# Transformer layer: normalisation, multi-head attention and a routed mixture of eight experts

A Trainium2 kernel in raw Bass, and a series of changes to it. Each change is traced through the code, then its result is given.

The kernel normalises the tokens and projects V, then runs attention over eight head pairs and four sequences, and finally adds the outputs of eight experts. Attention is a walk over 32 units, `u = 4 * pair + b`, in which every engine runs its own `unit` function and `par` alternates the buffers. The tensor engine writes scores to PSUM banks 0 to 3, projections and the scores for the maximum to banks 4 and 5, attention values to bank 6 (`o_psum`), and softmax sums and output shares to bank 7 (`den_psum`). The scalar engine takes exponents and copies PSUM out, the vector engine reduces maxima and inverts sums, gpsimd adds probabilities and shares, and the sync engine moves rows by DMA. Within the walk, counted semaphores order the engines, and most counts are linear in `u`.

## The inputs

The reference program's inputs, by name, type and shape:

~~~text
L0_attn_h: float32 [4, 512, 128]
L0_attn_Wq: float32 [128, 1024]
L0_attn_Wk: float32 [128, 1024]
L0_attn_Wv: float32 [128, 1024]
L0_attn_Wo: float32 [1024, 128]
L0_attn_gamma: float32 [128]
L0_attn_beta: float32 [128]
L0_ffn_router_w: float32 [8, 128]
L0_ffn_gate_w: float32 [8, 128, 256]
L0_ffn_gate_b: float32 [8, 256]
L0_ffn_up_w: float32 [8, 128, 256]
L0_ffn_up_b: float32 [8, 256]
L0_ffn_down_w: float32 [8, 256, 128]
L0_ffn_down_b: float32 [8, 128]
~~~

## The kernel

This version passes the check below. Parts that the changes do not touch are left out, as marked.

~~~python
from contextlib import ExitStack
import concourse.bass as bass
from concourse import mybir
ALU = mybir.AluOpType
ACT = mybir.ActivationFunctionType
AX = mybir.AxisListType
F32 = mybir.dt.float32
F32R = mybir.dt.float32r
P = 128
B, S, D = 4, 512, 128
T = B * S
NT = T // P
TB = S // P
DH = 64
NP = 8
E = 8
F = 256
NF = F // P
EPS = 1e-5
SCALE = DH ** -0.5
def layer_kernel(nc: bass.Bass, x, wq, wk, wv, wo, gamma, beta, router_w,
                 gate_w, gate_b, up_w, up_b, down_w, down_b, out):
    xr = x.rearrange("b (t p) d -> p (b t) d", p=P)
    outr = out.rearrange("b (t p) d -> p (b t) d", p=P)
    with ExitStack() as ctx:
        def sb(stack, name, shape, dt=F32):
            return stack.enter_context(nc.sbuf_tensor(name, shape, dt))
        def sem(name):
            return ctx.enter_context(nc.semaphore(name))
# ... lines 30 to 40 left out
        psum = ctx.enter_context(nc.psum_tensor("psum", [P, 8, 512], F32))
# ... lines 42 to 45 left out
def prepare_phase(nc, ctx, sb, sem, psum, ident, ones, x_in, xn, xt_hi, xt_lo, gb, logit, biast,
                  down_bias, small, xr, wq, wk, wv, wo, gamma, beta, router_w, gate_b, up_b, down_b):
    with ExitStack() as att:
# ... lines 49 to 75 left out
        with ExitStack() as prep:
# ... lines 77 to 89 left out
            def _(sp):
                for b in range(B):
                    sp.dma_start(x_in[:, TB * b:TB * b + TB, :], xr[:, TB * b:TB * b + TB, :])\
                      .then_inc(x_loaded[b], 16)
                sp.dma_start(wv_in[:, :], wv).then_inc(wv_loaded, 16)
                sp.dma_start(wqk[:, 0, :], wq).then_inc(weights_loaded, 16)
                sp.dma_start(wqk[:, 1, :], wk).then_inc(weights_loaded, 16)
                sp.dma_start(wo_sb[:, :, :], wo.rearrange("(n f) d -> f n d", f=P)).then_inc(weights_loaded, 16)
            @block.gpsimd
            def _(pool):
                pool.memset(ident[:, :], 0.0).then_inc(const_made, 1)
                pool.memset(ones[:, :], 1.0).then_inc(const_made, 1)
                pool.wait_ge(const_made, 2)
                pool.affine_select(out=ident[:, :], in_=ident[:, :], compare_op=ALU.not_equal, fill=1.0,
                                   base=0, pattern=[[-1, P]], channel_multiplier=1).then_inc(const_made, 1)
                pool.wait_ge(wv_loaded, 16)
                pool.tensor_copy(wv_hi[:, :], wv_in[:, :]).then_inc(wv_split, 1)
                pool.wait_ge(wv_split, 1)
                pool.tensor_tensor(wv_lo[:, :], wv_in[:, :], wv_hi[:, :].bitcast(F32), ALU.subtract)\
                    .then_inc(wv_split, 1)
            @block.scalar
            def _(act):
                act.dma_start(rows[0:E * NF, 0, :], gate_b.rearrange("e (c p) -> (e c) p", p=P))\
                   .then_inc(rows_loaded, 16)
                act.dma_start(rows[E * NF:2 * E * NF, 0, :], up_b.rearrange("e (c p) -> (e c) p", p=P))\
                   .then_inc(rows_loaded, 16)
                act.dma_start(router_rows, router_w).then_inc(rows_loaded, 16)
                act.dma_start(grow[:, 0, :], gamma.rearrange("(a n) -> a n", a=1)).then_inc(rows_loaded, 16)
                act.dma_start(grow[:, 1, :], beta.rearrange("(a n) -> a n", a=1)).then_inc(rows_loaded, 16)
                act.dma_start(down_bias[:, :], down_b).then_inc(rows_loaded, 16)
                for b in range(B):
                    act.wait_ge(var_ready, b + 1)
                    act.activation(small[:, 1, TB * b:TB * b + TB], small[:, 0, TB * b:TB * b + TB], ACT.Sqrt)\
                       .then_inc(root_ready, 1)
                for b in range(B):
                    act.wait_ge(xt_turned, b + 1)
                    act.activation(xt_hi[:, S * b:S * b + S], psum[:, bank_x + b, :], ACT.Copy)\
                       .then_inc(xt_hi_ready, 1)
                    act.activation(xt[:, S * b:S * b + S], psum[:, bank_x + b, :], ACT.Copy)\
                       .then_inc(xt_copied, 1)
                for t in range(NT):
                    act.wait_ge(v_ready, 2 * t + 1)
                    act.activation(v_all[:, t, 0:512], psum[:, bank_v + 2 * (t % 2), :], ACT.Copy)\
                       .then_inc(v_kept_act, 1)
            @block.vector
            def _(dve):
                step = 0
                for b in range(B):
                    g = slice(TB * b, TB * b + TB)
                    dve.wait_ge(x_loaded[b], 16)
                    for t in range(TB * b, TB * b + TB):
                        dve.bn_stats(stats[:, t, :], x_in[:, t, :]).then_inc(stat_step, 1)
                    step += TB
                    dve.wait_ge(stat_step, step)
                    for t in range(TB * b, TB * b + TB):
                        dve.bn_aggr(mv[:, t, :], stats[:, t, :]).then_inc(stat_step, 1)
                    step += TB
                    dve.wait_ge(stat_step, step)
                    dve.tensor_scalar(small[:, 0, g], mv[:, g, 1], EPS, None, ALU.add).then_inc(var_ready, 1)
                for b in range(B):
                    g = slice(TB * b, TB * b + TB)
                    dve.wait_ge(root_ready, b + 1)
                    step = reciprocal_root(dve, small, g, stat_step, step)
                    for t in range(TB * b, TB * b + TB):
                        dve.tensor_scalar(xn[:, t, :], x_in[:, t, :], mv[:, t, 0:1], small[:, 2, t:t + 1],
                                          ALU.subtract, ALU.mult).then_inc(xn_ready, 1)
                dve.wait_ge(weights_loaded, 48)
                dve.tensor_copy(wqk_hi[:, :, :], wqk[:, :, 0:P]).then_inc(w_split, 1)
                dve.wait_ge(w_split, 1)
                dve.tensor_tensor(wqk_lo[:, :, :], wqk[:, :, 0:P], wqk_hi[:, :, :].bitcast(F32), ALU.subtract)\
                   .then_inc(w_split, 1)
                for b in range(B):
                    dve.wait_ge(xt_hi_ready, b + 1)
                    dve.wait_ge(xt_copied, b + 1)
                    dve.tensor_tensor(xt_lo[:, S * b:S * b + S], psum[:, bank_x + b, :],
                                      xt_hi[:, S * b:S * b + S].bitcast(F32), ALU.subtract)\
                       .then_inc(xt_lo_ready, 1)
                dve.wait_ge(rows_turned, 1)
                dve.tensor_copy(biast[:, :, :].rearrange("p a n -> p (a n)"), psum[:, bank_x, 0:2 * E * NF])\
                   .then_inc(rows_kept, 1)
                dve.tensor_copy(rwt[:, :], psum[:, bank_x, 64:64 + E]).then_inc(rows_kept, 1)
                dve.tensor_copy(gb[:, :, :].rearrange("p a n -> p (a n)"), psum[:, bank_x, 128:128 + 2 * D])\
                   .then_inc(rows_kept, 1)
                for t in range(NT):
                    dve.wait_ge(v_ready, 2 * t + 2)
                    dve.tensor_copy(v_all[:, t, 512:1024], psum[:, bank_v + 1 + 2 * (t % 2), :])\
                       .then_inc(v_kept_dve, 1)
                dve.wait_ge(logits_ready, 1)
                dve.tensor_copy(logit[:, :, :].rearrange("p t e -> p (t e)"), psum[:, bank_x, 0:NT * E])\
                   .then_inc(logits_kept, 1)
            @block.tensor
            def _(pe):
                pe.wait_ge(const_made, 3)
                for b in range(B):
                    for k in range(TB):
                        pe.wait_ge(xn_ready, TB * b + k + 1)
                        mm = pe.transpose(psum[:, bank_x + b, P * k:P * k + P], xn[:, TB * b + k, :], ident[:, :])
                    mm.then_inc(xt_turned, 1)
                pe.wait_ge(rows_loaded, 96)
                pe.wait_ge(xt_lo_ready, 1)
                n = 2 * E * NF
                pe.transpose(psum[:, bank_x, 0:n], bias_rows, ident[0:n, 0:n])
                pe.transpose(psum[:, bank_x, 64:64 + E], router_rows, ident[0:E, 0:E])
                for a in range(2):
                    mm = pe.matmul(psum[:, bank_x, 128 + D * a:128 + D * a + D], ones[0:1, :], grow[:, a, :],
                                   start=True, stop=True)
                mm.then_inc(rows_turned, 1)
                pe.wait_ge(wv_split, 2)
                for t in range(NT):
                    pe.wait_ge(xt_lo_ready, t // TB + 1)
                    for half in range(2):
                        if t >= 2:
                            pe.wait_ge((v_kept_act, v_kept_dve)[half], t - 1)
                        bank = psum[:, bank_v + half + 2 * (t % 2), :]
                        cols, tok = slice(512 * half, 512 * half + 512), slice(P * t, P * t + P)
                        pe.matmul(bank, xt_hi[:, tok], wv_hi[:, cols], start=True, stop=False)
                        pe.matmul(bank, xt_hi[:, tok], wv_lo[:, cols], start=False, stop=False)
                        pe.matmul(bank, xt_lo[:, tok], wv_hi[:, cols], start=False, stop=True).then_inc(v_ready, 1)
                pe.wait_ge(rows_kept, 3)
                for t in range(NT):
                    mm = pe.matmul(psum[:, bank_x, E * t:E * t + E], xt[:, P * t:P * t + P], rwt[:, :],
                                   start=True, stop=True)
                mm.then_inc(logits_ready, 1)
        attention_phase(nc, att, sb, sem, psum, ident, ones, xn, xt_hi, xt_lo, wqk, wo_sb, v_all,
                        wqk_hi, wqk_lo, w_split)
def reciprocal_root(dve, small, g, stat_step, step):
    dve.reciprocal(small[:, 2, g], small[:, 1, g]).then_inc(stat_step, 1)
    dve.wait_ge(stat_step, step + 1)
    dve.tensor_tensor(small[:, 3, g], small[:, 2, g], small[:, 2, g], ALU.mult).then_inc(stat_step, 1)
    dve.wait_ge(stat_step, step + 2)
    dve.tensor_tensor(small[:, 3, g], small[:, 3, g], small[:, 0, g], ALU.mult).then_inc(stat_step, 1)
    dve.wait_ge(stat_step, step + 3)
    dve.tensor_scalar(small[:, 3, g], small[:, 3, g], -0.5, 1.5, ALU.mult, ALU.add).then_inc(stat_step, 1)
    dve.wait_ge(stat_step, step + 4)
    dve.tensor_tensor(small[:, 2, g], small[:, 2, g], small[:, 3, g], ALU.mult).then_inc(stat_step, 1)
    dve.wait_ge(stat_step, step + 5)
    return step + 5
def attention_phase(nc, att, sb, sem, psum, ident, ones, xn, xt_hi, xt_lo, wqk, wo_sb, v_all,
                    wqk_hi, wqk_lo, w_split):
    k_stack = sb(att, "k_stack", [P, 2, 2, S], F32R)
    q_stack = sb(att, "q_stack", [P, 2, 2, S], F32R)
    k_ones = sb(att, "k_ones", [DH + 2, 2, 2, S], F32R)
    q_max = sb(att, "q_max", [DH + 2, 2, 2, S], F32R)
    v_pair = sb(att, "v_pair", [P, 2, TB, P])
    probs = sb(att, "probs", [P, 2, TB, 2, S])
    psums = sb(att, "psums", [P, 3, 2, S])
    o_norm = sb(att, "o_norm", [P, S])
    inv_den = sb(att, "inv_den", [P, S])
    guess = sb(att, "guess", [P, S])
    o_raw = sb(att, "o_raw", [P, 2, S])
    share = sb(att, "share", [P, S])
    q_top = sb(att, "q_top", [P, 2, 2 * TB])
    neg = sb(att, "neg", [2 * TB, 2, 2, P], F32R)
    sc_bank, mx_bank = 0, 4
    q_bank, k_bank = mx_bank, mx_bank + 1
    o_psum = psum[:, 6, :]
    den_psum = psum[:, 7, :]
    turned = psum[0:2 * TB, q_bank, 0:P]
    ones_set = sem("ones_set")
    qk_ready = sem("qk_ready")
    hi_ready = sem("hi_ready")
    copied = [sem(f"copied{par}") for par in range(2)]
    o_copied = sem("o_copied")
    lo_ready = sem("lo_ready")
    top_scores = sem("top_scores")
    top_ready = sem("top_ready")
    top_turned = sem("top_turned")
    neg_ready = sem("neg_ready")
    max_rows = sem("max_rows")
    scores_ready = sem("scores_ready")
    probs_ready = sem("probs_ready")
    v_copied = [sem(f"v_copied{par}") for par in range(2)]
    part_sums = sem("part_sums")
    sums_ready = sem("sums_ready")
    pv_done = sem("pv_done")
    den_ready = sem("den_ready")
    log_ready = sem("log_ready")
    guess_ready = sem("guess_ready")
    inv_ready = sem("inv_ready")
    o_ready = sem("o_ready")
    wo_ready = sem("wo_ready")
    share_copied = sem("share_copied")
    added = sem("added")
    LAST = NP * B - 1
    def after(pair, b, n):
        return not isinstance(pair, int) or 4 * pair + b >= n
    def walk(eng, unit):
        for b in range(B):
            unit(0, b, 2)
        with eng.Fori(1, NP - 1) as pair:
            for b in range(B):
                unit(pair, b, 2)
        for b in range(B):
            unit(NP - 1, b, min(2, B - 1 - b))
    def following(pair, b, by=1):
        return (pair, b + by) if b + by < B else (pair + 1, b + by - B)
    def preceding(pair, b, by=1):
        return (pair, b - by) if b >= by else (pair - 1, b - by + B)
    with ExitStack() as run:
        block = run.enter_context(nc.Block())
        @block.tensor
        def _(pe):
            def project(pair, b):
                u, tok = 4 * pair + b, slice(S * b, S * b + S)
                pe.wait_ge(w_split, 2 * (pair + 1))
                for which, bank in ((1, k_bank), (0, q_bank)):
                    o = psum[:, bank, :]
                    if which == 0 and after(pair, b, 2):
                        pe.wait_ge(neg_ready, 2 * u)
                    elif which == 0 and after(pair, b, 1):
                        pe.wait_ge(neg_ready, 2)
                    pe.matmul(o, wqk_hi[:, which, :], xt_hi[:, tok], start=True, stop=False)
                    pe.matmul(o, wqk_lo[:, which, :], xt_hi[:, tok], start=False, stop=False)
                    pe.matmul(o, wqk_hi[:, which, :], xt_lo[:, tok], start=False, stop=True).then_inc(qk_ready, 1)
            def scores_for_max(pair, b, js):
                u, par = 4 * pair + b, b % 2
                for j in js:
                    h, qt = j // TB, j % TB
                    if j == 0:
                        pe.wait_ge(lo_ready, 4 * u + 4)
                    if j >= 2:
                        pe.wait_ge(top_ready, 8 * u + j - 1)
                    pe.matmul(psum[:, mx_bank + j % 2, :], q_stack[0:DH, par, h, P * qt:P * qt + P],
                              k_ones[0:DH, par, h, :], start=True, stop=True).then_inc(top_scores, 1)
            def turn_max(pair, b):
                u, par = 4 * pair + b, b % 2
                pe.wait_ge(top_ready, 8 * u + 8)
                pe.transpose(turned, q_top[:, par, :], ident[:, :]).then_inc(top_turned, 1)
            def scores_stacked(u, par, kt):
                for h in range(2):
                    pe.matmul(psum[:, sc_bank + 2 * (kt % 2) + h, :], k_stack[:, par, h, P * kt:P * kt + P],
                              q_stack[:, par, h, :], start=True, stop=False)
            def scores_rest(u, par, kt):
                for h in range(2):
                    mm = pe.matmul(psum[:, sc_bank + 2 * (kt % 2) + h, :], k_ones[:, par, h, P * kt:P * kt + P],
                                   q_max[:, par, h, :], start=False, stop=True)
                mm.then_inc(scores_ready, 1)
            def values(u, par, kt):
                for h in range(2):
                    mm = pe.matmul(o_psum[DH * h:DH * h + DH, :], v_pair[:, par, kt, DH * h:DH * h + DH],
                                   probs[:, par, kt, h, :], start=(kt == 0), stop=(kt == TB - 1))
                if kt == TB - 1:
                    mm.then_inc(pv_done, 1)
            def denominators(u, u_par, first=False):
                pe.wait_ge(sums_ready, u + 1)
                if not first:
                    pe.wait_ge(share_copied, u)
                for h in range(2):
                    mm = pe.matmul(den_psum[DH * h:DH * h + DH, :], ones[:, 0:DH], psums[:, u_par, h, :],
                                   start=True, stop=True)
                mm.then_inc(den_ready, 1)
            def output_share(pair, b):
                u, par = 4 * pair + b, b % 2
                pe.wait_ge(o_ready, u + 1)
                for t in range(TB):
                    mm = pe.matmul(den_psum[:, P * t:P * t + P], o_norm[:, P * t:P * t + P],
                                   wo_sb[:, pair, :], start=True, stop=True)
                mm.then_inc(wo_ready, 1)
            def unit(pair, b, left):
                u, par = 4 * pair + b, b % 2
                pe.wait_ge(copied[par], 16 * (u - par) + 32)
                scores_stacked(u, par, 0)
                scores_stacked(u, par, 1)
                if after(pair, b, 2):
                    output_share(*preceding(pair, b, 2))
                if left:
                    scores_for_max(*following(pair, b), range(0, 2))
                pe.wait_ge(max_rows, 32 * u + 32)
                scores_rest(u, par, 0)
                scores_rest(u, par, 1)
                if left:
                    scores_for_max(*following(pair, b), range(2, 4))
                pe.wait_ge(probs_ready, 4 * u + 1)
                scores_stacked(u, par, 2)
                scores_rest(u, par, 2)
                if left:
                    scores_for_max(*following(pair, b), range(4, 6))
                if after(pair, b, 1):
                    denominators(u - 1, 1 - par, not after(pair, b, 2))
                pe.wait_ge(v_copied[par], 8 * (u - par) + 16)
                if after(pair, b, 1):
                    pe.wait_ge(o_copied, u)
                values(u, par, 0)
                if left:
                    scores_for_max(*following(pair, b), range(6, 8))
                pe.wait_ge(probs_ready, 4 * u + 2)
                scores_stacked(u, par, 3)
                scores_rest(u, par, 3)
                values(u, par, 1)
                if left:
                    turn_max(*following(pair, b))
                for kt in range(2, TB):
                    pe.wait_ge(probs_ready, 4 * u + kt + 1)
                    values(u, par, kt)
                if left > 1:
                    project(*following(pair, b, 2))
            project(0, 0)
            scores_for_max(0, 0, range(8))
            turn_max(0, 0)
            project(0, 1)
            walk(pe, unit)
            output_share(NP - 1, B - 2)
            denominators(LAST, 1)
            output_share(NP - 1, B - 1)
        @block.scalar
        def _(act):
            def upper(pair, b):
                u, par = 4 * pair + b, b % 2
                act.wait_ge(qk_ready, 2 * u + 1)
                for h in range(2):
                    act.activation(k_ones[0:DH, par, h, :], psum[DH * h:DH * h + DH, k_bank, :], ACT.Copy)\
                       .then_inc(hi_ready, 1)
                act.wait_ge(qk_ready, 2 * u + 2)
                for h in range(2):
                    act.activation(q_stack[0:DH, par, h, :], psum[DH * h:DH * h + DH, q_bank, :], ACT.Copy)\
                       .then_inc(hi_ready, 1)
            def copy_output(u, par):
                act.wait_ge(pv_done, u + 1)
                act.activation(o_raw[:, par, :], o_psum, ACT.Copy).then_inc(o_copied, 1)
            def guess_inverse(u):
                act.wait_ge(den_ready, u + 1)
                act.activation(guess[:, :], den_psum, ACT.Ln).then_inc(log_ready, 1)
                act.wait_ge(log_ready, u + 1)
                act.activation(guess[:, :], guess[:, :], ACT.Exp, scale=-1.0).then_inc(guess_ready, 1)
            def copy_share(u, first):
                act.wait_ge(wo_ready, u + 1)
                if not first:
                    act.wait_ge(added, u)
                act.activation(share[:, :], den_psum, ACT.Copy).then_inc(share_copied, 1)
            def exponent(u, par, kt):
                act.wait_ge(scores_ready, 4 * u + kt + 1)
                act.activation(probs[:, par, kt, :, :], psum[:, sc_bank + 2 * (kt % 2):sc_bank + 2 * (kt % 2) + 2, :],
                               ACT.Exp, scale=SCALE).then_inc(probs_ready, 1)
            def unit(pair, b, left):
                u, par = 4 * pair + b, b % 2
                if after(pair, b, 2):
                    copy_share(u - 2, not after(pair, b, 3))
                    act.wait_ge(pv_done, u - 1)
                    act.wait_ge(sums_ready, u - 1)
                for kt in range(3):
                    exponent(u, par, kt)
                if after(pair, b, 1):
                    guess_inverse(u - 1)
                exponent(u, par, 3)
                copy_output(u, par)
                if left > 1:
                    upper(*following(pair, b, 2))
            act.preload_act_table_set("natural_log_exp_and_others")
            upper(0, 0)
            upper(0, 1)
            walk(act, unit)
            copy_share(LAST - 1, False)
            guess_inverse(LAST)
            copy_share(LAST, False)
        @block.vector
        def _(dve):
            def lower(pair, b):
                u, par = 4 * pair + b, b % 2
                dve.wait_ge(hi_ready, 4 * u + 2)
                for h in range(2):
                    dve.tensor_tensor(k_stack[DH:P, par, h, :], psum[DH * h:DH * h + DH, k_bank, :],
                                      k_ones[0:DH, par, h, :].bitcast(F32), ALU.subtract).then_inc(lo_ready, 1)
                dve.wait_ge(hi_ready, 4 * u + 4)
                for h in range(2):
                    dve.tensor_tensor(q_max[0:DH, par, h, :], psum[DH * h:DH * h + DH, q_bank, :],
                                      q_stack[0:DH, par, h, :].bitcast(F32), ALU.subtract).then_inc(lo_ready, 1)
            def maxima(pair, b, js):
                u, par = 4 * pair + b, b % 2
                for j in js:
                    dve.wait_ge(top_scores, 8 * u + j + 1)
                    dve.tensor_reduce(q_top[:, par, j:j + 1], psum[:, mx_bank + j % 2, :], AX.X, ALU.max)\
                       .then_inc(top_ready, 1)
            def negate(pair, b):
                u, par = 4 * pair + b, b % 2
                dve.wait_ge(top_turned, u + 1)
                dve.tensor_scalar(neg[:, par, 0, :], turned, -1.0, None, ALU.mult).then_inc(neg_ready, 1)
                dve.wait_ge(neg_ready, 2 * u + 1)
                dve.scalar_tensor_tensor(out=neg[:, par, 1, :], in0=turned, scalar=-1.0,
                                         in1=neg[:, par, 0, :].bitcast(F32), op0=ALU.mult, op1=ALU.subtract)\
                   .then_inc(neg_ready, 1)
            def invert(u):
                dve.wait_ge(guess_ready, u + 1)
                dve.tensor_tensor(inv_den[:, :], den_psum, guess[:, :], ALU.mult).then_inc(inv_ready, 1)
                dve.wait_ge(inv_ready, 2 * u + 1)
                dve.scalar_tensor_tensor(out=inv_den[:, :], in0=inv_den[:, :], scalar=2.0, in1=guess[:, :],
                                         op0=ALU.subtract, op1=ALU.mult).then_inc(inv_ready, 1)
            def split_weights(pair, u):
                dve.wait_ge(qk_ready, 2 * u + 2)
                src = wqk[:, :, bass.ds(pair * P, P)]
                dve.tensor_copy(wqk_hi[:, :, :], src).then_inc(w_split, 1)
                dve.wait_ge(w_split, 2 * pair + 1)
                dve.tensor_tensor(wqk_lo[:, :, :], src, wqk_hi[:, :, :].bitcast(F32), ALU.subtract)\
                   .then_inc(w_split, 1)
            def unit(pair, b, left):
                u = 4 * pair + b
                if left:
                    maxima(*following(pair, b), range(8))
                    negate(*following(pair, b))
                if after(pair, b, 1):
                    invert(u - 1)
                if left > 1:
                    lower(*following(pair, b, 2))
                if b == 1 and not (isinstance(pair, int) and pair == NP - 1):
                    split_weights(pair + 1, u + 2)
            dve.memset(k_ones[DH:DH + 2, :, :, :].rearrange("r a h s -> r (a h s)").bitcast(F32), 1.0)\
               .then_inc(ones_set, 1)
            lower(0, 0)
            maxima(0, 0, range(8))
            dve.wait_ge(ones_set, 1)
            negate(0, 0)
            lower(0, 1)
            walk(dve, unit)
            invert(LAST)
        @block.gpsimd
        def _(pool):
            def normalise(u, par):
                pool.wait_ge(o_copied, u + 1)
                pool.wait_ge(inv_ready, 2 * u + 2)
                pool.tensor_tensor(o_norm[:, :], o_raw[:, par, :], inv_den[:, :], ALU.mult).then_inc(o_ready, 1)
            def add_share(u, b, first):
                pool.wait_ge(share_copied, u + 1)
                if not first:
                    pool.wait_ge(added, u)
                total = xn[:, TB * b:TB * b + TB, :].rearrange("p t d -> p (t d)")
                pool.tensor_tensor(total, total, share[:, :], ALU.subtract).then_inc(added, 1)
            def unit(pair, b, left):
                u, par = 4 * pair + b, b % 2
                if after(pair, b, 2):
                    add_share(u - 2, (b + 2) % B, not after(pair, b, 3))
                pool.wait_ge(probs_ready, 4 * u + 2)
                if after(pair, b, 1):
                    pool.wait_ge(sums_ready, u)
                pool.tensor_tensor(psums[:, par, :, :], probs[:, par, 0, :, :], probs[:, par, 1, :, :], ALU.add)\
                    .then_inc(part_sums, 1)
                pool.wait_ge(probs_ready, 4 * u + 4)
                pool.tensor_tensor(psums[:, 2, :, :], probs[:, par, 2, :, :], probs[:, par, 3, :, :], ALU.add)\
                    .then_inc(part_sums, 1)
                if after(pair, b, 1):
                    normalise(u - 1, 1 - par)
                pool.wait_ge(part_sums, 2 * u + 2)
                pool.tensor_tensor(psums[:, par, :, :], psums[:, par, :, :], psums[:, 2, :, :], ALU.add)\
                    .then_inc(sums_ready, 1)
            walk(pool, unit)
            add_share(LAST - 1, B - 2, False)
            normalise(LAST, 1)
            add_share(LAST, B - 1, False)
        @block.sync
        def _(sp):
            def move_max(pair, b):
                u, par = 4 * pair + b, b % 2
                for part in range(2):
                    sp.wait_ge(neg_ready, 2 * u + part + 1)
                    row = q_max[DH + part:DH + part + 1, par, :, :].rearrange("r h (t q) -> r (h t) q", q=P)
                    sp.dma_start(row.bitcast(F32), neg[:, par, part, :].bitcast(F32)).then_inc(max_rows, 16)
            def copy_upper(pair, b):
                u, par = 4 * pair + b, b % 2
                sp.wait_ge(hi_ready, 4 * u + 2)
                sp.dma_start(k_stack[0:DH, par, :, :].bitcast(F32), k_ones[0:DH, par, :, :].bitcast(F32))\
                  .then_inc(copied[par], 16)
                sp.wait_ge(hi_ready, 4 * u + 4)
                sp.dma_start(q_stack[DH:P, par, :, :].bitcast(F32), q_stack[0:DH, par, :, :].bitcast(F32))\
                  .then_inc(copied[par], 16)
            def copy_v(pair, b):
                sp.dma_start(v_pair[:, b % 2, :, :], v_all[:, TB * b:TB * b + TB, bass.ds(pair * P, P)])\
                  .then_inc(v_copied[b % 2], 16)
            def unit(pair, b, left):
                if left and after(pair, b, 1):
                    sp.wait_ge(pv_done, 4 * pair + b)
                    copy_v(*following(pair, b))
                if left:
                    move_max(*following(pair, b))
                if left > 1:
                    copy_upper(*following(pair, b, 2))
            copy_upper(0, 0)
            copy_v(0, 0)
            copy_v(0, 1)
            move_max(0, 0)
            copy_upper(0, 1)
            walk(sp, unit)
def experts_phase(nc, sb, sem, psum, ident, ones, x_in, xn, xt_hi, xt_lo, gb, logit, biast, down_bias,
                  small, gate_w, up_w, down_w, outr):
    with ExitStack() as st:
# ... lines 572 to 609 left out
        def experts(eng, expert):
            with eng.Fori(0, E // 2) as twice:
                for par in range(2):
                    expert(2 * twice + par, par)
        @block.sync
        def _(sp):
            def expert(e, par):
                sp.dma_start(w_in[:, par, 0, :], gate_w[bass.ds(e, 1), :, :].rearrange("e d f -> d (e f)"))\
                  .then_inc(w_loaded[par], 16)
                sp.dma_start(w_in[:, par, 1, :], up_w[bass.ds(e, 1), :, :].rearrange("e d f -> d (e f)"))\
                  .then_inc(w_loaded[par], 16)
                sp.dma_start(wd[:, par, :, :], down_w[bass.ds(e, 1), :, :].rearrange("e (c p) d -> p (e c) d", p=P))\
                  .then_inc(w_loaded[par], 16)
            expert(0, 0)
            expert(1, 1)
            with sp.Fori(1, E // 2) as twice:
                for par in range(2):
                    e = 2 * twice + par
                    sp.wait_ge(w_parted, 2 * e - 2)
                    sp.wait_ge(down_ready, 4 * e - 4)
                    expert(e, par)
            for b in range(B):
                sp.wait_ge(out_ready, b + 1)
                sp.dma_start(outr[:, TB * b:TB * b + TB, :], norm[:, TB * b:TB * b + TB, :]).then_inc(stored, 16)
            sp.wait_ge(stored, 16 * B)
        @block.gpsimd
        def _(pool):
            def split(twice, par, first):
                e = 2 * twice + par
                pool.wait_ge(w_loaded[par], 48 * twice + 48)
                if not first:
                    pool.wait_ge(gate_ready, 8 * e - 8)
                pool.tensor_tensor(w_hi[:, par, :, :], w_in[:, par, :, :],
                                   ones[:, 0:1].unsqueeze(2).to_broadcast([P, 2, F]), ALU.mult)\
                    .then_inc(w_parted, 1)
                pool.wait_ge(w_parted, 2 * e + 1)
                pool.tensor_tensor(w_lo[:, par, :, :], w_in[:, par, :, :], w_hi[:, par, :, :].bitcast(F32),
                                   ALU.subtract).then_inc(w_parted, 1)
            split(0, 0, True)
            split(0, 1, True)
            with pool.Fori(1, E // 2) as twice:
                for par in range(2):
                    split(twice, par, False)
        @block.tensor
        def _(pe):
            def gate_up(e, par, blk, c, first):
                step = 8 * e + 2 * blk + c
                if first and blk == 0:
                    pass
                else:
                    pe.wait_ge(hid_ready, step - 1)
                tok, f = slice(S * blk, S * blk + S), slice(P * c, P * c + P)
                for which in range(2):
                    o = psum[:, gate_bank + 2 * c + which, :]
                    pe.matmul(o, w_hi[:, par, which, f], xt_hi[:, tok], start=True, stop=False)
                    pe.matmul(o, w_lo[:, par, which, f], xt_hi[:, tok], start=False, stop=False)
                    mm = pe.matmul(o, w_hi[:, par, which, f], xt_lo[:, tok], start=False, stop=True)
                mm.then_inc(gate_ready, 1)
            def down(e, par, blk, first):
                n = 4 * e + blk
                pe.wait_ge(hid_ready, 2 * n + 2)
                if not (first and blk < 2):
                    pe.wait_ge(y_added, 4 * n - 4)
                for t in range(TB):
                    for c in range(NF):
                        mm = pe.matmul(psum[:, down_bank + blk % 2, P * t:P * t + P],
                                       hid[:, blk % 2, c, P * t:P * t + P], wd[:, par, c, :],
                                       start=(c == 0), stop=(c == NF - 1))
                mm.then_inc(down_ready, 1)
            def expert(e, par, first):
                pe.wait_ge(w_parted, 2 * e + 2)
                for blk in range(B):
                    for c in range(NF):
                        gate_up(e, par, blk, c, first)
                    if blk:
                        down(e, par, blk - 1, first)
                    elif not first:
                        down(e - 1, 1 - par, B - 1, False)
            expert(0, 0, True)
            pe.wait_ge(prob_ready, 1)
            for b in range(B):
                bank = 6 + b % 2
                if b >= 2:
                    pe.wait_ge(probt_kept, b - 1)
                for k in range(TB):
                    mm = pe.transpose(psum[0:E, bank, P * k:P * k + P], prob[:, TB * b + k, :], ident[:, :])
                mm.then_inc(probt_turned, 1)
            for b in range(B):
                bank = 6 + b % 2
                pe.wait_ge(probt_kept, B)
                if b >= 2:
                    pe.wait_ge(bias_kept, b - 1)
                for k in range(TB):
                    t = TB * b + k
                    mm = pe.matmul(psum[:, bank, P * k:P * k + P], probt[:, P * t:P * t + P], down_bias[:, :],
                                   start=True, stop=True)
                mm.then_inc(bias_ready, 1)
            expert(1, 1, False)
            with pe.Fori(1, E // 2) as twice:
                for par in range(2):
                    expert(2 * twice + par, par, False)
            down(E - 1, 1, B - 1, False)
        @block.scalar
        def _(act):
            act.wait_ge(base_var, 1)
            act.activation(small[:, 1, :], small[:, 0, :], ACT.Sqrt).then_inc(base_root, 1)
            act.wait_ge(shifted, 1)
            act.activation(prob[:, :, :], logit[:, :, :], ACT.Exp).then_inc(exp_ready, 1)
            def expert(e, par):
                act.wait_ge(bias_set, e + 1)
                for blk in range(B):
                    for c in range(NF):
                        step = 8 * e + 2 * blk + c
                        act.wait_ge(gate_ready, step + 1)
                        if not (isinstance(e, int) and e == 0 and blk == 0):
                            act.wait_ge(hid_ready, step - 1)
                        act.activation(gated[:, c, :], psum[:, gate_bank + 2 * c, :], ACT.Silu,
                                       bias=bias_now[:, par, 0, c:c + 1])\
                           .then_inc(silu_ready, 1)
            expert(0, 0)
            expert(1, 1)
            with act.Fori(1, E // 2) as twice:
                for par in range(2):
                    expert(2 * twice + par, par)
        @block.vector
        def _(dve):
# ... lines 736 to 802 left out
            def set_bias(e, par):
                if not isinstance(e, int) or e:
                    dve.wait_ge(silu_ready, 8 * e)
                dve.tensor_scalar(bias_now[:, par, :, :], biast[:, :, bass.ds(NF * e, NF)], 0.0, None, ALU.add)\
                   .then_inc(bias_set, 1)
                dve.wait_ge(bias_set, e + 1)
            def multiply(e, par, blk, c):
                step = 8 * e + 2 * blk + c
                dve.wait_ge(silu_ready, step + 1)
                if not (isinstance(e, int) and e == 0 and blk < 2):
                    dve.wait_ge(down_ready, 4 * e + blk - 1)
                dve.scalar_tensor_tensor(out=hid[:, blk % 2, c, :], in0=psum[:, gate_bank + 2 * c + 1, :],
                                         scalar=bias_now[:, par, 1, c:c + 1], in1=gated[:, c, :], op0=ALU.add, op1=ALU.mult)\
                   .then_inc(hid_ready, 1)
            def add_expert(e, blk, zero=False):
                n = 4 * e + blk
                dve.wait_ge(down_ready, n + 1)
                for k in range(TB):
                    t = TB * blk + k
                    if not zero:
                        dve.wait_ge(y_added, 4 * n + k - 15)
                    dve.scalar_tensor_tensor(out=y[:, t, :], in0=psum[:, down_bank + blk % 2, P * k:P * k + P],
                                             scalar=prob[:, t, bass.ds(e, 1)], in1=y[:, t, :],
                                             op0=ALU.mult, op1=ALU.add).then_inc(y_added, 1)
            def expert(e, par, first):
                set_bias(e, par)
                for blk in range(B):
                    for c in range(NF):
                        multiply(e, par, blk, c)
                    if blk:
                        add_expert(e, blk - 1, first)
                    elif not first:
                        add_expert(e - 1, B - 1, isinstance(e, int) and e == 1)
            set_bias(0, 0)
            for blk in range(2):
# ... lines 838 to 850 left out
            for b in range(B):
                dve.wait_ge(bias_ready, b + 1)
                part = norm[:, TB * b:TB * b + TB, :].rearrange("p t d -> p (t d)")
                dve.tensor_tensor(part, psum[:, 6 + b % 2, :], part, ALU.add).then_inc(bias_kept, 1)
            expert(1, 1, False)
            with dve.Fori(1, E // 2) as twice:
                for par in range(2):
                    expert(2 * twice + par, par, False)
            add_expert(E - 1, B - 1)
            dve.wait_ge(bias_kept, B)
# ... lines 861 to 864 left out
_INS = ['L0_attn_h', 'L0_attn_Wq', 'L0_attn_Wk', 'L0_attn_Wv', 'L0_attn_Wo', 'L0_attn_gamma', 'L0_attn_beta',
        'L0_ffn_router_w', 'L0_ffn_gate_w', 'L0_ffn_gate_b', 'L0_ffn_up_w', 'L0_ffn_up_b', 'L0_ffn_down_w',
        'L0_ffn_down_b']
_OUTS = [((4, 512, 128), 'float32')]
def kernel(**inputs):
# ... lines 870 to 872 left out
    from concourse.bass_utils import run_bass_kernel_spmd as _run
    nc = _bacc.Bacc("TRN2", target_bir_lowering=False, num_devices=1)
    arrays, args = {}, []
    for name in _INS:
        a = _np.ascontiguousarray(inputs[name])
        arrays[f"in_{name}_dram"] = a
        args.append(nc.dram_tensor(f"in_{name}_dram", a.shape, _mybir.dt.from_np(a.dtype), kind="ExternalInput").ap())
    for i, (shape, dtype) in enumerate(_OUTS):
        dt = _mybir.dt.from_np(_np.dtype(dtype))
        args.append(nc.dram_tensor(f"out_{i}_dram", shape, dt, kind="ExternalOutput").ap())
# ... lines 883 to 887 left out
~~~

## The check

Each version is built for the chip and then run in the instruction-level simulator with its race detector on. The run must end, and the outputs must be finite and agree with the reference within bounds. A version can fail by a data race (a PSUM bank conflict among them), a semaphore race, a deadlock, NaN or inf, wrong values, a read of memory that it has not written, or a refusal by the build. The simulator fills memory that was never written with NaN and refuses most reads of bytes that still belong to an earlier tile.

## Change 1, to the kernel above

~~~diff
--- before.py
+++ after.py
@@ -357,8 +357,14 @@
                 pe.wait_ge(max_rows, 32 * u + 32)
                 scores_rest(u, par, 0)
                 scores_rest(u, par, 1)
+                if after(pair, b, 1):
+                    pe.wait_ge(o_copied, u)
+                if after(pair, b, 2):
+                    output_share(*preceding(pair, b, 2))
+                if after(pair, b, 1):
+                    denominators(u - 1, 1 - par)
                 if left:
-                    scores_for_max(*following(pair, b), range(2, 4))
+                    scores_for_max(*following(pair, b), range(0, 2))
                 pe.wait_ge(probs_ready, 4 * u + 1)
                 scores_stacked(u, par, 2)
                 scores_rest(u, par, 2)
~~~

The change inserts a wait on `o_copied` and calls to `output_share` and `denominators` after the first two `scores_rest` calls, and gives the next `scores_for_max` call `range(0, 2)`. Two things are to be checked: whether each unit issues `scores_for_max` once for every `j` that `maxima` reduces, and whether `wo_ready` and `den_ready` rise as `copy_share` and `guess_inverse` count them.

In `unit(0, 0)` `left` is 2, so `scores_for_max` for u = 1 runs with `range(0, 2)`, `range(0, 2)` again, `range(4, 6)` and `range(6, 8)`. That gives eight increments of `top_scores`, but j = 0 and 1 come twice and j = 2 and 3 never. `maxima` reduces j = 0 once `top_scores` reaches 8 + 0 + 1 = 9, which the first j = 0 matmul supplies, and reads bank 4.

The second j = 0 matmul writes bank 4 too. Its only wait, `lo_ready` at 8, was met for the first one, and the `top_ready` wait applies only to `j >= 2`. The `max_rows` wait in between counts rows of unit 0. Nothing holds this write behind the reduction, and both cover partitions 0 to 127. The Trainium skill's PSUM page calls such a pair a hardware collision that corrupts the read.

From unit 1 `denominators` is called twice for `u - 1`, and from unit 2 `output_share` for `u - 2`. `den_ready` and `wo_ready` then rise by two where `guess_inverse` and `copy_share` count one. Unit 0 takes neither guard, so bank 4 is met first.

Verdict: it fails with a data race.

Result: the version failed with a data race.

~~~text
PsumBankConflict: PSUM bank conflict (core 0): DVE READ(psum) and the earlier PE WRITE(psum) both use PSUM bank 4, partitions 0-31, and nothing orders them: the earlier instruction is PE instruction #164 and engine DVE is only synchronized with PE instructions through #158. Two engines may not access one 2048-byte PSUM bank within the same 32-partition quadrant at the same time, reads included and whether or not their bytes overlap (here partitions 0-127 on PE and 0-127 on DVE): the bank is one single-ported RAM per partition and the hardware does not arbitrate. On trn2 the NEFF runs to completion and NRT reports TRAINIUM_NC_ERROR_TYPE_PSUM_COLLISION (NRT_EXEC_COMPLETED_WITH_ERR, code 1004), a colliding read can return corrupted data and a colliding Activation or DVE write is mostly dropped; measured for every pairing of a PE write, an Activation read or write and a DVE read or write in one block, clean across quadrants and across banks. Order the two with a semaphore wait, or put them on different banks. (neuron-cc's scheduler fences such pairs, in a pass concourse does not run; Tile serializes the accesses to each PSUM bank.)
[cut]
~~~

## Change 2, to the kernel above

~~~diff
--- before.py
+++ after.py
@@ -445,12 +445,12 @@
         def _(dve):
             def lower(pair, b):
                 u, par = 4 * pair + b, b % 2
-                dve.wait_ge(hi_ready, 4 * u + 2)
                 for h in range(2):
+                    dve.wait_ge(hi_ready, 4 * u + h + 1)
                     dve.tensor_tensor(k_stack[DH:P, par, h, :], psum[DH * h:DH * h + DH, k_bank, :],
                                       k_ones[0:DH, par, h, :].bitcast(F32), ALU.subtract).then_inc(lo_ready, 1)
-                dve.wait_ge(hi_ready, 4 * u + 4)
                 for h in range(2):
+                    dve.wait_ge(hi_ready, 4 * u + h + 3)
                     dve.tensor_tensor(q_max[0:DH, par, h, :], psum[DH * h:DH * h + DH, q_bank, :],
                                       q_stack[0:DH, par, h, :].bitcast(F32), ALU.subtract).then_inc(lo_ready, 1)
             def maxima(pair, b, js):
~~~

The change replaces the two waits on `hi_ready` in `lower` with one wait before each of its four subtractions. Two things are to be checked: whether each `hi_ready` count implies that the half of `k_ones` or `q_stack` read next is written, and whether the vector and scalar engines, when both read `k_bank` or `q_bank`, stay in different partition quadrants.

`upper` issues four activations per unit on the scalar queue, each with `.then_inc(hi_ready, 1)`: K half 0, K half 1, Q half 0, Q half 1. The queue is strict FIFO and no other printed line raises `hi_ready`, so counts 4u + 1 to 4u + 4 mean those four halves in that order. `lower` waits for `4 * u + h + 1` before it reads `k_ones[0:DH, par, h, :]`, and for `4 * u + h + 3` before it reads `q_stack[0:DH, par, h, :]`. Each count covers the half read next.

At 4u + 1 the vector engine reads `k_bank` on partitions 0 to 63 while the scalar engine can be reading the same bank on 64 to 127. Those are quadrants 0 and 1 against 2 and 3, and the Trainium skill's PSUM page lets two engines use different quadrants of one bank together. At 4u + 2 the scalar engine has left bank 5 for bank 4. At 4u + 3 the Q halves split the same way. `lo_ready` still rises four times, so `scores_for_max` reuses the banks only after all four subtractions.

Verdict: it passes the check.

Result: the version passed the check.

## Change 3, to the kernel above

~~~diff
--- before.py
+++ after.py
@@ -330,10 +330,8 @@
                                    probs[:, par, kt, h, :], start=(kt == 0), stop=(kt == TB - 1))
                 if kt == TB - 1:
                     mm.then_inc(pv_done, 1)
-            def denominators(u, u_par, first=False):
+            def denominators(u, u_par):
                 pe.wait_ge(sums_ready, u + 1)
-                if not first:
-                    pe.wait_ge(share_copied, u)
                 for h in range(2):
                     mm = pe.matmul(den_psum[DH * h:DH * h + DH, :], ones[:, 0:DH], psums[:, u_par, h, :],
                                    start=True, stop=True)
@@ -342,7 +340,7 @@
                 u, par = 4 * pair + b, b % 2
                 pe.wait_ge(o_ready, u + 1)
                 for t in range(TB):
-                    mm = pe.matmul(den_psum[:, P * t:P * t + P], o_norm[:, P * t:P * t + P],
+                    mm = pe.matmul(o_psum[:, P * t:P * t + P], o_norm[:, P * t:P * t + P],
                                    wo_sb[:, pair, :], start=True, stop=True)
                 mm.then_inc(wo_ready, 1)
             def unit(pair, b, left):
@@ -350,37 +348,42 @@
                 pe.wait_ge(copied[par], 16 * (u - par) + 32)
                 scores_stacked(u, par, 0)
                 scores_stacked(u, par, 1)
-                if after(pair, b, 2):
-                    output_share(*preceding(pair, b, 2))
-                if left:
-                    scores_for_max(*following(pair, b), range(0, 2))
                 pe.wait_ge(max_rows, 32 * u + 32)
                 scores_rest(u, par, 0)
                 scores_rest(u, par, 1)
+                if after(pair, b, 1):
+                    pe.wait_ge(o_copied, u)
+                if after(pair, b, 2):
+                    output_share(*preceding(pair, b, 2))
+                if after(pair, b, 1):
+                    denominators(u - 1, 1 - par)
                 if left:
-                    scores_for_max(*following(pair, b), range(2, 4))
+                    scores_for_max(*following(pair, b), range(0, 2))
                 pe.wait_ge(probs_ready, 4 * u + 1)
                 scores_stacked(u, par, 2)
                 scores_rest(u, par, 2)
                 if left:
-                    scores_for_max(*following(pair, b), range(4, 6))
-                if after(pair, b, 1):
-                    denominators(u - 1, 1 - par, not after(pair, b, 2))
-                pe.wait_ge(v_copied[par], 8 * (u - par) + 16)
-                if after(pair, b, 1):
-                    pe.wait_ge(o_copied, u)
-                values(u, par, 0)
-                if left:
-                    scores_for_max(*following(pair, b), range(6, 8))
+                    scores_for_max(*following(pair, b), range(2, 3))
                 pe.wait_ge(probs_ready, 4 * u + 2)
                 scores_stacked(u, par, 3)
                 scores_rest(u, par, 3)
+                if left:
+                    scores_for_max(*following(pair, b), range(3, 4))
+                pe.wait_ge(v_copied[par], 8 * (u - par) + 16)
+                if after(pair, b, 2):
+                    pe.wait_ge(share_copied, u - 1)
+                values(u, par, 0)
+                if left:
+                    scores_for_max(*following(pair, b), range(4, 6))
                 values(u, par, 1)
                 if left:
+                    scores_for_max(*following(pair, b), range(6, 8))
+                pe.wait_ge(probs_ready, 4 * u + 3)
+                values(u, par, 2)
+                if left:
                     turn_max(*following(pair, b))
-                for kt in range(2, TB):
-                    pe.wait_ge(probs_ready, 4 * u + kt + 1)
-                    values(u, par, kt)
+                pe.wait_ge(probs_ready, 4 * u + 4)
+                values(u, par, 3)
                 if left > 1:
                     project(*following(pair, b, 2))
             project(0, 0)
@@ -388,8 +391,10 @@
             turn_max(0, 0)
             project(0, 1)
             walk(pe, unit)
+            pe.wait_ge(o_copied, LAST + 1)
             output_share(NP - 1, B - 2)
             denominators(LAST, 1)
+            pe.wait_ge(share_copied, LAST)
             output_share(NP - 1, B - 1)
         @block.scalar
         def _(act):
@@ -415,7 +420,7 @@
                 act.wait_ge(wo_ready, u + 1)
                 if not first:
                     act.wait_ge(added, u)
-                act.activation(share[:, :], den_psum, ACT.Copy).then_inc(share_copied, 1)
+                act.activation(share[:, :], o_psum, ACT.Copy).then_inc(share_copied, 1)
             def exponent(u, par, kt):
                 act.wait_ge(scores_ready, 4 * u + kt + 1)
                 act.activation(probs[:, par, kt, :, :], psum[:, sc_bank + 2 * (kt % 2):sc_bank + 2 * (kt % 2) + 2, :],
@@ -423,14 +428,15 @@
             def unit(pair, b, left):
                 u, par = 4 * pair + b, b % 2
                 if after(pair, b, 2):
+                    act.wait_ge(sums_ready, u - 1)
+                exponent(u, par, 0)
+                exponent(u, par, 1)
+                if after(pair, b, 2):
                     copy_share(u - 2, not after(pair, b, 3))
-                    act.wait_ge(pv_done, u - 1)
-                    act.wait_ge(sums_ready, u - 1)
-                for kt in range(3):
-                    exponent(u, par, kt)
+                exponent(u, par, 2)
+                exponent(u, par, 3)
                 if after(pair, b, 1):
                     guess_inverse(u - 1)
-                exponent(u, par, 3)
                 copy_output(u, par)
                 if left > 1:
                     upper(*following(pair, b, 2))
@@ -524,11 +530,11 @@
                 pool.wait_ge(probs_ready, 4 * u + 4)
                 pool.tensor_tensor(psums[:, 2, :, :], probs[:, par, 2, :, :], probs[:, par, 3, :, :], ALU.add)\
                     .then_inc(part_sums, 1)
-                if after(pair, b, 1):
-                    normalise(u - 1, 1 - par)
                 pool.wait_ge(part_sums, 2 * u + 2)
                 pool.tensor_tensor(psums[:, par, :, :], psums[:, par, :, :], psums[:, 2, :, :], ALU.add)\
                     .then_inc(sums_ready, 1)
+                if after(pair, b, 1):
+                    normalise(u - 1, 1 - par)
             walk(pool, unit)
             add_share(LAST - 1, B - 2, False)
             normalise(LAST, 1)
~~~

The change sends `output_share` to `o_psum`, drops the `share_copied` wait from `denominators`, and reorders the work of the tensor, scalar and gpsimd units. Two things are to be checked: whether `o_psum` passes between `values` and `output_share` only after `copy_output` or `copy_share` has read it, and whether `denominators` refills `den_psum` only after `guess_inverse` and `invert` have read the previous sums.

`copy_output` of unit 4 waits for `pv_done` 5, reads `o_psum` and raises `o_copied` to 5. Tensor unit 5 runs `pe.wait_ge(o_copied, u)` before `output_share` writes share 3 there. That share raises `wo_ready` to 4, `copy_share(3)` reads bank 6 and raises `share_copied` to 4, and `pe.wait_ge(share_copied, u - 1)` holds `values(u, par, 0)` for exactly 4. Behind the loop `o_copied` 32 precedes share 30 and `share_copied` 31 precedes share 31. The bank changes hands after a read each time.

`denominators(4)` in unit 5 replaces the sums of unit 3. The `Ln` of `guess_inverse(3)` is complete at its `log_ready` wait, ahead of `copy_output` of unit 4, so `o_copied` 5 covers it. `invert(3)` brings `inv_ready` to 8 before `normalise(3)` raises `o_ready` to 4, which `output_share` of share 3 awaits just ahead. `denominators(LAST, 1)` has `o_copied` 32 and `o_ready` 31 in front of it.

`copy_share(3)` stands behind exponents 0 and 1, whose scores the tensor queue issues before share 3, so these waits form no circle.

Verdict: it passes the check.

Result: the version passed the check.

## Change 4, on top of change 3

~~~diff
--- before.py
+++ after.py
@@ -244,7 +244,7 @@
     q_bank, k_bank = mx_bank, mx_bank + 1
     o_psum = psum[:, 6, :]
     den_psum = psum[:, 7, :]
-    turned = psum[0:2 * TB, q_bank, 0:P]
+    turned = psum[0:2 * TB, 7, 0:P]
     ones_set = sem("ones_set")
     qk_ready = sem("qk_ready")
     hi_ready = sem("hi_ready")
@@ -294,10 +294,6 @@
                 pe.wait_ge(w_split, 2 * (pair + 1))
                 for which, bank in ((1, k_bank), (0, q_bank)):
                     o = psum[:, bank, :]
-                    if which == 0 and after(pair, b, 2):
-                        pe.wait_ge(neg_ready, 2 * u)
-                    elif which == 0 and after(pair, b, 1):
-                        pe.wait_ge(neg_ready, 2)
                     pe.matmul(o, wqk_hi[:, which, :], xt_hi[:, tok], start=True, stop=False)
                     pe.matmul(o, wqk_lo[:, which, :], xt_hi[:, tok], start=False, stop=False)
                     pe.matmul(o, wqk_hi[:, which, :], xt_lo[:, tok], start=False, stop=True).then_inc(qk_ready, 1)
@@ -348,33 +344,35 @@
                 pe.wait_ge(copied[par], 16 * (u - par) + 32)
                 scores_stacked(u, par, 0)
                 scores_stacked(u, par, 1)
-                pe.wait_ge(max_rows, 32 * u + 32)
-                scores_rest(u, par, 0)
-                scores_rest(u, par, 1)
                 if after(pair, b, 1):
                     pe.wait_ge(o_copied, u)
                 if after(pair, b, 2):
                     output_share(*preceding(pair, b, 2))
+                pe.wait_ge(max_rows, 32 * u + 32)
+                scores_rest(u, par, 0)
+                scores_rest(u, par, 1)
+                if left:
+                    scores_for_max(*following(pair, b), range(0, 2))
                 if after(pair, b, 1):
                     denominators(u - 1, 1 - par)
                 if left:
-                    scores_for_max(*following(pair, b), range(0, 2))
+                    scores_for_max(*following(pair, b), range(2, 3))
                 pe.wait_ge(probs_ready, 4 * u + 1)
                 scores_stacked(u, par, 2)
                 scores_rest(u, par, 2)
                 if left:
-                    scores_for_max(*following(pair, b), range(2, 3))
+                    scores_for_max(*following(pair, b), range(3, 4))
                 pe.wait_ge(probs_ready, 4 * u + 2)
                 scores_stacked(u, par, 3)
                 scores_rest(u, par, 3)
                 if left:
-                    scores_for_max(*following(pair, b), range(3, 4))
+                    scores_for_max(*following(pair, b), range(4, 5))
                 pe.wait_ge(v_copied[par], 8 * (u - par) + 16)
                 if after(pair, b, 2):
                     pe.wait_ge(share_copied, u - 1)
                 values(u, par, 0)
                 if left:
-                    scores_for_max(*following(pair, b), range(4, 6))
+                    scores_for_max(*following(pair, b), range(5, 6))
                 values(u, par, 1)
                 if left:
                     scores_for_max(*following(pair, b), range(6, 8))
@@ -433,10 +431,10 @@
                 exponent(u, par, 1)
                 if after(pair, b, 2):
                     copy_share(u - 2, not after(pair, b, 3))
+                if after(pair, b, 1):
+                    guess_inverse(u - 1)
                 exponent(u, par, 2)
                 exponent(u, par, 3)
-                if after(pair, b, 1):
-                    guess_inverse(u - 1)
                 copy_output(u, par)
                 if left > 1:
                     upper(*following(pair, b, 2))
@@ -489,10 +487,12 @@
             def unit(pair, b, left):
                 u = 4 * pair + b
                 if left:
-                    maxima(*following(pair, b), range(8))
-                    negate(*following(pair, b))
+                    maxima(*following(pair, b), range(4))
                 if after(pair, b, 1):
                     invert(u - 1)
+                if left:
+                    maxima(*following(pair, b), range(4, 8))
+                    negate(*following(pair, b))
                 if left > 1:
                     lower(*following(pair, b, 2))
                 if b == 1 and not (isinstance(pair, int) and pair == NP - 1):
@@ -527,14 +527,14 @@
                     pool.wait_ge(sums_ready, u)
                 pool.tensor_tensor(psums[:, par, :, :], probs[:, par, 0, :, :], probs[:, par, 1, :, :], ALU.add)\
                     .then_inc(part_sums, 1)
+                if after(pair, b, 1):
+                    normalise(u - 1, 1 - par)
                 pool.wait_ge(probs_ready, 4 * u + 4)
                 pool.tensor_tensor(psums[:, 2, :, :], probs[:, par, 2, :, :], probs[:, par, 3, :, :], ALU.add)\
                     .then_inc(part_sums, 1)
                 pool.wait_ge(part_sums, 2 * u + 2)
                 pool.tensor_tensor(psums[:, par, :, :], psums[:, par, :, :], psums[:, 2, :, :], ALU.add)\
                     .then_inc(sums_ready, 1)
-                if after(pair, b, 1):
-                    normalise(u - 1, 1 - par)
             walk(pool, unit)
             add_share(LAST - 1, B - 2, False)
             normalise(LAST, 1)
~~~

The change puts `turned` in bank 7, drops the `neg_ready` waits from `project`, and moves `output_share`, `guess_inverse`, `invert` and `normalise` earlier. Two things are to be checked: whether bank 7 passes between `turned` and `den_psum` only after `negate`, or `guess_inverse` and `invert`, have read it, and whether the waits linking `maxima`, `invert`, `guess_inverse` and `normalise` form no cycle.

In vector unit 5 the reductions j = 4 to 7 for u = 6 follow `invert(4)`. That call starts on `guess_ready` 5, after the `Ln` has read `den_psum`, and its own read ends before its `inv_ready` wait. `turn_max` awaits `top_ready` 56, all eight reductions, so it writes `turned` after both readers. Unit 6 refills bank 7 behind `max_rows` 224, and `move_max` sends its second row only on `neg_ready` 14, after both reads by `negate`. The same 56 covers the last readers of banks 4 and 5, so `project` needs no `neg_ready` wait.

Tensor unit 5 reaches `denominators(4)` on `o_copied` 5, `o_ready` 4, `max_rows` 192, `lo_ready` 28 and `sums_ready` 5, all raised by work of unit 4. `guess_inverse(4)` stands behind exponents 0 and 1 and `copy_share(3)`, whose inputs precede `denominators(4)`. `invert(4)` stands behind four reductions. Matmul j = 3 needs `probs_ready` 21 and `top_ready` 50, from exponent 0 and reduction j = 1. `normalise(4)` needs `inv_ready` 10, and `o_ready` 5 is first awaited in unit 6. No wait points back.

Verdict: it passes the check.

Result: the version passed the check.

## Change 5, to the kernel above

~~~diff
--- before.py
+++ after.py
@@ -350,15 +350,19 @@
                 pe.wait_ge(copied[par], 16 * (u - par) + 32)
                 scores_stacked(u, par, 0)
                 scores_stacked(u, par, 1)
+                if after(pair, b, 1):
+                    pe.wait_ge(o_copied, u)
                 if after(pair, b, 2):
                     output_share(*preceding(pair, b, 2))
-                if left:
-                    scores_for_max(*following(pair, b), range(0, 2))
                 pe.wait_ge(max_rows, 32 * u + 32)
                 scores_rest(u, par, 0)
                 scores_rest(u, par, 1)
                 if left:
-                    scores_for_max(*following(pair, b), range(2, 4))
+                    scores_for_max(*following(pair, b), range(0, 2))
+                if after(pair, b, 1):
+                    denominators(u - 1, 1 - par)
+                if left:
+                    scores_for_max(*following(pair, b), range(2, 3))
                 pe.wait_ge(probs_ready, 4 * u + 1)
                 scores_stacked(u, par, 2)
                 scores_rest(u, par, 2)
@@ -415,7 +419,7 @@
                 act.wait_ge(wo_ready, u + 1)
                 if not first:
                     act.wait_ge(added, u)
-                act.activation(share[:, :], den_psum, ACT.Copy).then_inc(share_copied, 1)
+                act.activation(share[:, :], o_psum, ACT.Copy).then_inc(share_copied, 1)
             def exponent(u, par, kt):
                 act.wait_ge(scores_ready, 4 * u + kt + 1)
                 act.activation(probs[:, par, kt, :, :], psum[:, sc_bank + 2 * (kt % 2):sc_bank + 2 * (kt % 2) + 2, :],
@@ -521,11 +525,11 @@
                     pool.wait_ge(sums_ready, u)
                 pool.tensor_tensor(psums[:, par, :, :], probs[:, par, 0, :, :], probs[:, par, 1, :, :], ALU.add)\
                     .then_inc(part_sums, 1)
+                if after(pair, b, 1):
+                    normalise(u - 1, 1 - par)
                 pool.wait_ge(probs_ready, 4 * u + 4)
                 pool.tensor_tensor(psums[:, 2, :, :], probs[:, par, 2, :, :], probs[:, par, 3, :, :], ALU.add)\
                     .then_inc(part_sums, 1)
-                if after(pair, b, 1):
-                    normalise(u - 1, 1 - par)
                 pool.wait_ge(part_sums, 2 * u + 2)
                 pool.tensor_tensor(psums[:, par, :, :], psums[:, par, :, :], psums[:, 2, :, :], ALU.add)\
                     .then_inc(sums_ready, 1)
~~~

The change reorders `output_share` and the early `scores_for_max` calls, adds a `denominators` call, makes `copy_share` read `o_psum`, and moves `normalise` earlier. Two things are to be checked: whether `copy_share` reads the bank in which `output_share` leaves its result, and whether the `scores_for_max` calls of a unit raise `top_scores` for all eight `j` that `maxima` awaits.

`output_share` still writes `den_psum[:, P * t:P * t + P]`, bank 7, while `copy_share` now reads `o_psum`, bank 6. The share added to `xn` would be attention values instead of the projected output. A second `denominators` call per unit also doubles `den_ready`. These faults need `after(pair, b, 2)` and `after(pair, b, 1)`, so unit 0 runs neither, and the second place stops the kernel there.

In unit 0 the calls for u = 1 use `range(0, 2)`, `range(2, 3)`, `range(4, 6)` and `range(6, 8)`. j = 3 is absent, so seven increments join the prologue's eight and `top_scores` ends at 15. None of the seven is blocked: j = 4 to 7 await `top_ready` 11 to 14, and each earlier matmul frees one more reduction.

`maxima` waits for 8 + 7 + 1 = 16 for its eighth column, with `top_ready` at 15. The tensor queue reaches `turn_max`, which awaits `top_ready` 16. The next matmul that raises `top_scores` belongs to unit 1, behind `turn_max`. Neither engine can move. The last two `values` calls of unit 0 also stand behind it, so `pv_done` never reaches the 1 that `copy_output` awaits.

Verdict: it deadlocks.

Result: the version deadlocked.

~~~text
DeadlockException: Deadlock detected!
simulate(): machine quiescent with 64 timeline(s) still parked — deadlock:
  core 0 I-1547: parked on SemWait { wait: SyncWait { sync_type: semaphore, id: 143, ant_name: Some("pv_done"), wait_mode: sem_ge_imm, wait_value: Some(1), wait_reg: None }, receive_overhead_ns: 8 }
  core 0 I-1549: parked on DeviceAcquire { device: Engine { engine: Activation, component: WAIT_STAGE }, role: OTHER, parts: DeviceParts { mask: 65535, mode: 0 } }
  core 0 I-1550: parked on DeviceAcquire { device: Engine { engine: Activation, component: WAIT_STAGE }, role: OTHER, parts: DeviceParts { mask: 65535, mode: 0 } }
  core 0 I-1552: parked on DeviceAcquire { device: Engine { engine: Activation, component: WAIT_STAGE }, role: OTHER, parts: DeviceParts { mask: 65535, mode: 0 } }
[cut]
~~~

## Change 6, on top of change 3

~~~diff
--- before.py
+++ after.py
@@ -330,8 +330,10 @@
                                    probs[:, par, kt, h, :], start=(kt == 0), stop=(kt == TB - 1))
                 if kt == TB - 1:
                     mm.then_inc(pv_done, 1)
-            def denominators(u, u_par):
+            def denominators(u, u_par, first=False):
                 pe.wait_ge(sums_ready, u + 1)
+                if not first:
+                    pe.wait_ge(share_copied, u)
                 for h in range(2):
                     mm = pe.matmul(den_psum[DH * h:DH * h + DH, :], ones[:, 0:DH], psums[:, u_par, h, :],
                                    start=True, stop=True)
~~~

The change gives `denominators` a `first` parameter again and, unless it is set, a wait for `share_copied` to reach `u`. Two things are to be checked: whether `copy_share` can raise `share_copied` to that count without needing anything the tensor engine issues after the wait, and whether the count is reachable at the first call and at `denominators(LAST, 1)`.

In tensor unit 5 `denominators(u - 1, 1 - par)` passes 4, so the new wait asks for `share_copied` 4, which `copy_share(3)` supplies. In scalar unit 5 that copy follows `sums_ready` 4, raised by gpsimd unit 3, and exponents 0 and 1. These need `scores_ready` 21 and 22 from the two `scores_rest` calls issued earlier in tensor unit 5. The copy needs `wo_ready` 4, raised by the `output_share` directly ahead of the call, and `added` 3 from `add_share(2)` at the head of gpsimd unit 4. Everything it needs from the tensor engine stands in front of the wait.

The first call is in unit 1, passes 0 and asks for `share_copied` 0, which holds at once. Unit 2 asks for 1, from `copy_share(0)`. The loop makes the copies of shares 0 to 29, in units 2 to 31. `copy_share(LAST - 1, False)` then raises the count to 31 on `wo_ready` 31, given by the share issued before `denominators(LAST, 1)`, and on `added` 30 from gpsimd unit 31. That call asks for 31. Both ends are reachable, and an added wait removes no order.

Verdict: it passes the check.

Result: the version passed the check.

## Change 7, on top of change 3

~~~diff
--- before.py
+++ after.py
@@ -355,33 +355,33 @@
                     pe.wait_ge(o_copied, u)
                 if after(pair, b, 2):
                     output_share(*preceding(pair, b, 2))
+                if left:
+                    scores_for_max(*following(pair, b), range(0, 2))
                 if after(pair, b, 1):
                     denominators(u - 1, 1 - par)
                 if left:
-                    scores_for_max(*following(pair, b), range(0, 2))
+                    scores_for_max(*following(pair, b), range(2, 3))
                 pe.wait_ge(probs_ready, 4 * u + 1)
                 scores_stacked(u, par, 2)
                 scores_rest(u, par, 2)
                 if left:
-                    scores_for_max(*following(pair, b), range(2, 3))
+                    scores_for_max(*following(pair, b), range(3, 5))
                 pe.wait_ge(probs_ready, 4 * u + 2)
                 scores_stacked(u, par, 3)
                 scores_rest(u, par, 3)
                 if left:
-                    scores_for_max(*following(pair, b), range(3, 4))
+                    scores_for_max(*following(pair, b), range(5, 7))
                 pe.wait_ge(v_copied[par], 8 * (u - par) + 16)
                 if after(pair, b, 2):
                     pe.wait_ge(share_copied, u - 1)
                 values(u, par, 0)
                 if left:
-                    scores_for_max(*following(pair, b), range(4, 6))
+                    scores_for_max(*following(pair, b), range(7, 8))
                 values(u, par, 1)
                 if left:
-                    scores_for_max(*following(pair, b), range(6, 8))
+                    turn_max(*following(pair, b))
                 pe.wait_ge(probs_ready, 4 * u + 3)
                 values(u, par, 2)
-                if left:
-                    turn_max(*following(pair, b))
                 pe.wait_ge(probs_ready, 4 * u + 4)
                 values(u, par, 3)
                 if left > 1:
@@ -433,10 +433,10 @@
                 exponent(u, par, 1)
                 if after(pair, b, 2):
                     copy_share(u - 2, not after(pair, b, 3))
+                if after(pair, b, 1):
+                    guess_inverse(u - 1)
                 exponent(u, par, 2)
                 exponent(u, par, 3)
-                if after(pair, b, 1):
-                    guess_inverse(u - 1)
                 copy_output(u, par)
                 if left > 1:
                     upper(*following(pair, b, 2))
~~~

The change regroups the `scores_for_max` calls around `denominators` and `values`, issues `turn_max` before the third `values` call, and moves `guess_inverse` ahead of the last two `exponent` calls. Two things are to be checked: whether `den_ready` can reach the count `guess_inverse` awaits before those exponents run, and whether all eight `j` are scored once, with `turn_max` writing `turned` only after `maxima` has read them.

`denominators(4)` in tensor unit 5 raises `den_ready` to 5. Ahead of it stand waits for `max_rows` 192, `o_copied` 5, `o_ready` 4, `lo_ready` 28 and `sums_ready` 5. They come from `move_max`, `copy_output`, `normalise`, `lower` and the gpsimd sums, all done in unit 4. The first `probs_ready` wait of unit 5 comes later in the queue. `guess_inverse(4)` follows exponents 0 and 1 and `copy_share(3)`, whose scores and share are issued before `denominators(4)`. It therefore completes without exponents 2 and 3, and these then run.

The ranges are (0, 2), (2, 3), (3, 5), (5, 7) and (7, 8), so each j from 0 to 7 occurs once and `top_scores` rises by eight. For j of 2 and more, `pe.wait_ge(top_ready, 8 * u + j - 1)` covers the reduction two places back, the last reader of the same bank. `turn_max` waits for `top_ready` at `8 * u + 8`, so all eight are read before `turned` is written in bank 4. No tensor write to that bank follows until `project(7)`, whose Q part waits for `neg_ready` 14, after both reads by `negate` of u = 6.

Verdict: it passes the check.

Result: the version passed the check.

## Change 8, on top of change 7

~~~diff
--- before.py
+++ after.py
@@ -451,12 +451,12 @@
         def _(dve):
             def lower(pair, b):
                 u, par = 4 * pair + b, b % 2
-                dve.wait_ge(hi_ready, 4 * u + 2)
                 for h in range(2):
+                    dve.wait_ge(hi_ready, 4 * u + h + 1)
                     dve.tensor_tensor(k_stack[DH:P, par, h, :], psum[DH * h:DH * h + DH, k_bank, :],
                                       k_ones[0:DH, par, h, :].bitcast(F32), ALU.subtract).then_inc(lo_ready, 1)
-                dve.wait_ge(hi_ready, 4 * u + 4)
                 for h in range(2):
+                    dve.wait_ge(hi_ready, 4 * u + h + 3)
                     dve.tensor_tensor(q_max[0:DH, par, h, :], psum[DH * h:DH * h + DH, q_bank, :],
                                       q_stack[0:DH, par, h, :].bitcast(F32), ALU.subtract).then_inc(lo_ready, 1)
             def maxima(pair, b, js):
~~~

The change makes `lower` wait on `hi_ready` separately for each half of K and of Q, where it waited for both halves together. Two things are to be checked: whether concurrent scalar and vector reads of `k_bank` or `q_bank` fall in different partition quadrants, and whether `upper` raises `hi_ready` in the order that the counts `4 * u + h + 1` and `4 * u + h + 3` assume.

`upper` reads `psum[DH * h:DH * h + DH, k_bank, :]`, and `lower` reads the same slices. When `hi_ready` reaches 4u + 1, the scalar engine goes on to h = 1, partitions 64 to 127 of bank 5, while the vector engine subtracts h = 0, partitions 0 to 63. No 32-partition quadrant is shared. When the vector engine takes h = 1 at 4u + 2, both scalar reads of bank 5 are complete and that engine is in `q_bank`, bank 4. At 4u + 3 the two engines split bank 4 by the same halves, and at 4u + 4 the scalar engine is finished with it.

The increments follow the loops of `upper`: two `k_ones` copies after `qk_ready` 2u + 1, then two `q_stack` copies after 2u + 2, each adding one on a strict FIFO queue. With h = 0 and 1, `4 * u + h + 1` names the K copies and `4 * u + h + 3` the Q copies. Since `qk_ready` rises behind all matmuls of unit u - 2, which share `par`, and matmuls complete in program order, `k_stack` and `q_max` have no reader left when `lower` overwrites them.

Verdict: it passes the check.

Result: the version passed the check.
